# A change to a kernel

A Trainium2 kernel in raw Bass. Each change is traced through the code before it is run; then its result is given, and at the end why.

## The inputs

From the reference program:

~~~python
kernel_name = 'mk_xattn_ffn_d2_seqx_r8_a6fca3'
~~~

The reference program's inputs, by name, type and shape:

~~~text
x: float32 [8, 256, 128]
ctx_1024: float32 [8, 256, 128]
L0_xattn_Wq: float32 [128, 128]
L0_xattn_bq: float32 [128]
L0_xattn_Wk: float32 [128, 128]
L0_xattn_bk: float32 [128]
L0_xattn_Wv: float32 [128, 128]
L0_xattn_bv: float32 [128]
L0_xattn_Wo: float32 [128, 128]
L0_xattn_bo: float32 [128]
L0_ffn_w1: float32 [512, 128]
L0_ffn_b1: float32 [512]
L0_ffn_w2: float32 [128, 512]
L0_ffn_b2: float32 [128]
L1_xattn_wq: float32 [128, 128]
L1_xattn_bq: float32 [128]
L1_xattn_wk: float32 [128, 128]
L1_xattn_bk: float32 [128]
L1_xattn_wv: float32 [128, 128]
L1_xattn_bv: float32 [128]
L1_xattn_wo: float32 [128, 128]
L1_xattn_bo: float32 [128]
L1_ffn_gate_w: float32 [8, 128]
L1_ffn_expert_gate: float32 [8, 352, 128]
L1_ffn_expert_up: float32 [8, 352, 128]
L1_ffn_expert_down: float32 [8, 128, 352]
L1_ffn_shared_gate: float32 [352, 128]
L1_ffn_shared_up: float32 [352, 128]
L1_ffn_shared_down: float32 [128, 352]
~~~

## The kernel

This version passes the check below. Parts that the changes do not touch are left out, as marked.

~~~python
from contextlib import ExitStack
import numpy as np
import concourse.bass as bass
from concourse import mybir
F32 = mybir.dt.float32
F16 = mybir.dt.float16
BF16 = mybir.dt.bfloat16
U32 = mybir.dt.uint32
ALU = mybir.AluOpType
ACT = mybir.ActivationFunctionType
AX = mybir.AxisListType
P = 128
NB = 8
S = 256
D = 128
H = 16
HD = D // H
G = H // 2
NT = NB * S
TILES = NT // P
FF = 512
FT = FF // P
E = 8
NE = E + 1
FE = 352
FTE = [(0, 128), (128, 128), (256, 96)]
QP = 127.0
MIN_RANGE = 1e-6
LN_EPS = 1e-5
SM_SCALE = float(HD) ** -0.5
MAXROW = 64.0
ROUND = 12582912.0
T_K = -50
T_V = -45
T_X = -42
T_Q = -40
T_S = -24
T_MX = -6
T_AV = 5
T_O1 = 20
T_O2 = 24
T_OUT = 28
T_XT = 33
T_FIRST, T_LAST = T_K, 16 * (NB - 1) + T_XT + 1
def issued(offset, t, per=1):
    return per * min(NB, max(0, -((offset - t) // 16)))
def due(offset, t):
    m, r = divmod(t - offset, 16)
    return m if r == 0 and 0 <= m < NB else None
def head_of(k):
    half, j, c = k // 8, (k // 4) % 2, k % 4
    g = 4 * half + c
    return half, j, c, g, 2 * g + j
def layers(nc, io, out):
    ctx = ExitStack()
    with ctx:
        def sb(name, shape, dt=F32):
            return ctx.enter_context(nc.sbuf_tensor(name, shape, dt))
        def sem(name):
            return ctx.enter_context(nc.semaphore(name))
        ps = ctx.enter_context(nc.psum_tensor("ps", [P, 8, 512], F32))
        ps_st = [0, 1, 2]
        ps_s = [3, 4]
        AVB, BA, BB = 5, 6, 7
        x = sb("x", [P, TILES, D])
        xb = sb("xb", [P, 2, 2, D])
        xn = sb("xn", [P, 2, 2, D])
        xp = sb("xp", [P, 2, 2, D])
# ... lines 69 to 71 left out
        ident = sb("ident", [P, P])
# ... lines 73 to 88 left out
        QS = sb("QS", [P, 4, G, S], F16)
        KP = sb("KP", [P, 4, G, 2, S], F16)
        VA = sb("VA", [P, 4, 2, G * 80])
# ... lines 92 to 99 left out
        mv = sb("mv", [P, 2, 2, 2])
        sd = sb("sd", [P, 2, 2])
        rs = sb("rs", [P, 2, 2])
        st6p = sb("st6p", [P, 2, 2, 6])
        mvp = sb("mvp", [P, 2, 2, 2])
        sdp = sb("sdp", [P, 2, 2])
        rsp = sb("rsp", [P, 2, 2])
        neghalf = sb("neghalf", [P, 2])
        ones = sb("ones", [P, P])
# ... lines 109 to 117 left out
        hb = sb("hb", [P, FT, NT])
        hq = Pt[:, 0, :, :].rearrange("p a b -> p (a b)").bitcast(BF16).rearrange("p (f c t) -> p f c t", f=FT, c=2)
        w12 = hb[:, 0, 0:2 * FF]
        wst = sb("wst", [P, 2, 2 * FE])
        whi = sb("whi", [P, NE, 2 * FE], F16)
        wlo = sb("wlo", [P, NE, 2 * FE], F16)
        wd = hb[:, 1:3, :].rearrange("p a b -> p (a b)")[:, 0:NE * 3 * D].rearrange("p (e f d) -> p e f d", e=NE, f=3)
        gw = sb("gw", [P, E])
        xhi = hb[:, 0, 0:NT // 2].bitcast(F16)
        xlo = hb[:, 0, NT // 2:NT].bitcast(F16)
        rt_sb = hb[:, 3, :]
        lg, pr, t8, i8, oh0, oh1, comb = (rt_sb[:, P * i:P * i + P].rearrange("p (t e) -> p t e", e=E) for i in range(7))
        i8 = i8.bitcast(U32)
        oh = rt_sb[:, 4 * P:6 * P].rearrange("p (a t e) -> p a t e", a=2, e=E)
        i8f = rt_sb[:, 7 * P:7 * P + 2 * TILES].rearrange("p (t a) -> p t a", a=2)
        r1 = rt_sb[:, 8 * P:8 * P + TILES]
        r2 = rt_sb[:, 8 * P + TILES:8 * P + 2 * TILES]
        iota = sb("iota", [P, TILES, E])
        sg = Pt[:, :, :, :].rearrange("p a b c -> p (a b c)")[:, 3072:4096].rearrange("p (q t) -> p q t", q=2)
        hh = Pt[:, :, :, :].rearrange("p a b c -> p (a b c)")[:, 0:3072].rearrange("p (q f t) -> p q f t", q=2, f=3)
        in_w = sem("in_w")
        in_x = sem("in_x")
        in_wd = sem("in_wd")
        in_kp = sem("in_kp")
        in_e = [sem("in_e0"), sem("in_e1")]
        in_ctx = [sem("in_ctx0"), sem("in_ctx1")]
        memset_done = sem("memset_done")
# ... lines 145 to 155 left out
        s_mm = sem("s_mm"); s_max = sem("s_max"); mx_t = sem("mx_t"); negm_ev = sem("negm_ev")
        st_mm = sem("st_mm"); exp_done = sem("exp_done"); av_mm = sem("av_mm"); raw_ev = sem("raw_ev")
# ... lines 158 to 163 left out
        hq_a = sem("hq_a"); hq_b = sem("hq_b"); f2_mm = sem("f2_mm"); f2_ev = sem("f2_ev"); ffn_out = sem("ffn_out")
        e_hi = sem("e_hi"); e_lo = sem("e_lo")
        x2hi = sem("x2hi"); x2lo = sem("x2lo"); r_mm = sem("r_mm")
        rt = sem("rt")
        g_mm = sem("g_mm"); u_mm = sem("u_mm"); silu = sem("silu"); h_done = sem("h_done"); d_mm = sem("d_mm"); acc = sem("acc")
        stored = sem("stored")
        NW = 0
        block = ctx.enter_context(nc.Block())
        x_dram = io["x"].rearrange("b (a p) d -> p (b a) d", p=P)
        out_dram = out.rearrange("b (a p) d -> p (b a) d", p=P)
        weights = [
            (ident[:, :], io["c_ident"]), (cos[:, :], io["c_cos"]), (sin[:, :], io["c_sin"]),
            (w_at[:, :, :, :], io["w_at"]), (w_sw[:, :, :], io["w_sw"]),
            (b_at[:, :, :], io["b_at"]), (b_sw[:, :], io["b_sw"]),
            (bv[:, :, :], io["bv"].partition_broadcast(P)), (bo[:, :, :], io["bo"].partition_broadcast(P)),
            (w12, io["w12"]), (b1[:, :], io["b1"]), (b2[:, :], io["b2"].partition_broadcast(P)),
            (gw[:, :], io["gw"]),
            (iota[:, :, :], io["c_iota"].partition_broadcast(P)),
        ]
        ALL_W = 16 * len(weights)
        @block.sync
        def _(sp):
            for b in range(NB):
                if b < 2:
                    sp.dma_start(ctxT[:, b, :], io["ctxT"][b]).then_inc(in_ctx[b], 16)
            for dst, src in weights:
                sp.dma_start(dst, src).then_inc(in_w, 16)
            sp.dma_start(x[:, :, :], x_dram).then_inc(in_x, 16)
            for e in range(2):
                sp.dma_start(wst[:, e, :], io["wgu"][e]).then_inc(in_e[e], 16)
            sp.wait_ge(zero_done, 2)
            for i in range(4):
                sp.dma_start(KP[96:98, i], io["c_kp"]).then_inc(in_kp, 16)
            for L in range(2):
                if L == 1:
                    sp.wait_ge(hq_b, 16)
                    sp.dma_start(wd, io["wd"]).then_inc(in_wd, 16)
                for t in range(T_FIRST, T_LAST + 1):
                    m = due(T_K + 8, t)
                    if m is not None:
                        n = NB * L + m
                        if n + 2 < 2 * NB:
                            sp.wait_ge(k_mm, n + 1)
                            sp.wait_ge(v_mm, n + 1)
                            sp.dma_start(ctxT[:, n % 2, :], io["ctxT"][(n + 2) % NB]).then_inc(in_ctx[n % 2], 16)
                        if n >= 4:
                            sp.wait_ge(st_mm, H * (n - 3))
                        sp.wait_ge(k_hi, n + 1)
                        for r in range(2):
                            for j in range(2):
# ... lines 214 to 224 left out
                    if m is not None:
# ... lines 226 to 232 left out
                        for r in (1, 3):
                            sp.dma_start(QS[16 * r:16 * r + 16, n % 4, :, :], qlo[:, n % 2, :]).then_inc(qs_in[n % 4], 16)
                    m = due(T_MX + 1, t)
                    if m is not None:
                        n = NB * L + m
                        sp.wait_ge(negm_ev, n + 1)
                        sp.dma_start(QS[96:98, n % 4, :, :], negm[:, n % 2, :]).then_inc(m_in[n % 4], 16)
                    m = due(T_O1 + 4, t)
                    if m is not None and NB * L + m + 2 < NE:
                        n = NB * L + m
                        sp.wait_ge(e_lo, n + 1)
                        sp.dma_start(wst[:, n % 2, :], io["wgu"][n + 2]).then_inc(in_e[n % 2], 16)
            for c in range(4):
                sp.wait_ge(acc, NE * 16 - 12 + 4 * c)
                sp.dma_start(out_dram[:, 4 * c:4 * c + 4, :], x[:, 4 * c:4 * c + 4, :]).then_inc(stored, 16)
            sp.wait_ge(stored, 64)
        @block.gpsimd
        def _(pool):
            nc.gpsimd.memset(neghalf[:, :], -0.5).then_inc(memset_done, 1)
            nc.gpsimd.memset(ones[:, :], 1.0).then_inc(memset_done, 1)
            nc.gpsimd.memset(VA[:, :, :, :], 0.0).then_inc(memset_done, 1)
            va5 = VA[:, :, :, :].rearrange("p b k (g w) -> p (b k) g w", g=G)
            pool.wait_ge(memset_done, 3)
            nc.gpsimd.memset(va5[:, :, :, 16:17], 1.0).then_inc(memset_done, 1)
            nc.gpsimd.memset(va5[:, :, :, 49:50], 1.0).then_inc(memset_done, 1)
            def split_expert(e):
                pool.wait_ge(e_hi, e + 1)
                nc.gpsimd.tensor_tensor(wlo[:, e, :], wst[:, e % 2, :], whi[:, e, :], ALU.subtract).then_inc(e_lo, 1)
            def pre_norm(n):
                pool.wait_ge(pre_mv, 2 * (n + 1))
                if n >= 2:
                    pool.wait_ge(pre_n, 2 * (n - 1))
                nc.gpsimd.tensor_scalar(sd[:, n % 2, :], mv[:, n % 2, :, 1], LN_EPS, None, ALU.add).then_inc(pre_sd, 1)
                pool.wait_ge(pre_sd, n + 1)
                nc.gpsimd.tensor_tensor(rs[:, n % 2, :], sd[:, n % 2, :], neghalf[:, :], ALU.pow).then_inc(pre_rs, 1)
            def post_norm(n):
                pool.wait_ge(post_mv, 2 * (n + 1))
                if n >= 2:
                    pool.wait_ge(post_n, 2 * (n - 1))
                nc.gpsimd.tensor_scalar(sdp[:, n % 2, :], mvp[:, n % 2, :, 1], LN_EPS, None, ALU.add).then_inc(post_sd, 1)
                pool.wait_ge(post_sd, n + 1)
                nc.gpsimd.tensor_tensor(rsp[:, n % 2, :], sdp[:, n % 2, :], neghalf[:, :], ALU.pow).then_inc(post_rs, 1)
            pool.wait_ge(in_w, ALL_W)
            pool.wait_ge(in_x, 16)
            for L in range(2):
                if L == 1:
                    pool.wait_ge(ffn_out, 4)
                for t in range(T_FIRST, T_LAST + 1):
# ... lines 281 to 311 left out
                    if m is not None:
                        n = NB * L + m
                        if n >= 2:
                            pool.wait_ge(x_new, n - 1)
                        for a in range(2):
                            ins = nc.gpsimd.tensor_tensor(xb[:, n % 2, a, :], x[:, 2 * m + a, :], bo[:, L, :], ALU.add)
# ... lines 318 to 320 left out
                    m = due(T_OUT + 2, t)
                    if m is not None:
                        post_norm(NB * L + m)
            pool.wait_ge(stored, 64)
        @block.tensor
        def _(pe):
            mm = nc.tensor.matmul
            def spread_max(i):
                pe.wait_ge(gm_a, i + 1)
                if i:
                    pe.wait_ge(gm_s, i)
                pe.transpose(ps[0:1, BA, 0:P], g1[:, i:i + 1], ident[:, :]).then_inc(gm_t, 1)
                pe.wait_ge(gm_b, i + 1)
                mm(ps[:, BA, P:P + 1], ones[0:1, :], g1[0:1, 4 + i:5 + i], start=True, stop=True).then_inc(gm_bc, 1)
            pe.wait_ge(in_w, ALL_W)
            pe.wait_ge(memset_done, 5)
# ... lines 337 to 339 left out
            for L in range(2):
                for t in range(T_FIRST, T_LAST + 1):
# ... lines 342 to 486 left out
                    if m is not None:
                        n = NB * L + m
                        pe.wait_ge(post_n, 2 * (n + 1))
                        pe.wait_ge(v_ev, NB * L + issued(T_V, t))
                        pe.wait_ge(xt_ev, NB * L + issued(T_X, t))
                        pe.wait_ge(x_new, NB * L + issued(T_OUT, t))
                        pe.wait_ge(negm_ev, NB * L + issued(T_MX, t))
                        pe.wait_ge(onT_ev, NB * L + issued(T_O2, t))
                        for a in range(2):
                            ins = pe.transpose(ps[:, BB, P * a:P * a + P], xp[:, n % 2, a, :], ident[:, :])
                        ins.then_inc(post_t, 1)
                if L == 0:
                    spread_max(2)
                    for c in range(4):
                        for f in range(FT):
# ... lines 502 to 506 left out
                            mm(ps[:, ps_st[i % 2], :], w1q[:, P * f:P * f + P], xq[:, 512 * c:512 * c + 512],
                               start=True, stop=True).then_inc(f1_mm, 1)
                    spread_max(3)
                    for c in range(4):
# ... lines 511 to 513 left out
                        for a in range(4):
                            for f in range(FT):
                                ins = mm(ps[:, ps_s[c % 2], P * a:P * a + P], hq[:, f, c % 2, P * a:P * a + P],
                                         w2q[:, f, :], start=(f == 0), stop=(f == FT - 1))
                        ins.then_inc(f2_mm, 1)
            pe.wait_ge(post_ev, 2 * NB)
            for i in range(TILES):
                ins = mm(ps[:, BA, E * i:E * i + E], xT[:, P * i:P * i + P], gw[:, :], start=True, stop=True)
            ins.then_inc(r_mm, 1)
            pe.wait_ge(e_lo, NE)
            pe.wait_ge(x2lo, 4)
            pe.wait_ge(in_wd, 16)
            i = 0
            for q in range(4 * NE + 1):
                if q < 4 * NE:
                    e, c = divmod(q, 4)
                    for f, (f0, fn) in enumerate(FTE):
                        for gu, s_in, s_free in ((0, g_mm, silu), (1, u_mm, h_done)):
                            if i >= 2:
# ... lines 533 to 538 left out
                            mm(ps[0:fn, bank, :], wlo[:, e, w0:w0 + fn], xhi[:, cols],
                               start=False, stop=True).then_inc(s_in, 1)
                        i += 1
                if q >= 1:
                    p = q - 1
                    e = p // 4
                    pe.wait_ge(h_done, 3 * (p + 1))
                    if p >= 2:
                        pe.wait_ge(acc, 4 * (p - 1))
                    for a in range(4):
                        for f, (f0, fn) in enumerate(FTE):
                            ins = mm(ps[:, 4 + p % 2, P * a:P * a + P], hh[0:fn, p % 2, f, P * a:P * a + P],
                                     wd[0:fn, e, f, :], start=(f == 0), stop=(f == 2))
                    ins.then_inc(d_mm, 1)
        @block.scalar
        def _(act):
            A = nc.scalar.activation
            def split_expert(e):
                act.wait_ge(in_e[e % 2], 16 * (e // 2 + 1))
                A(whi[:, e, :], wst[:, e % 2, :], ACT.Identity).then_inc(e_hi, 1)
            act.wait_ge(in_w, ALL_W)
            for L in range(2):
# ... lines 561 to 649 left out
                if L == 0:
# ... lines 651 to 657 left out
                    for c in range(4):
                        for f in range(FT):
                            A(hb[:, f, 512 * c:512 * c + 512], hb[:, f, 512 * c:512 * c + 512], ACT.Copy,
                              scale=sc[:, 6:7], bias=ROUND).then_inc(hq_a, 1)
            act.wait_ge(post_ev, 2 * NB)
            for c in range(4):
                A(xhi[:, 512 * c:512 * c + 512], xT[:, 512 * c:512 * c + 512], ACT.Copy).then_inc(x2hi, 1)
            act.wait_ge(rt, 3)
            A(pr[:, :, :], lg[:, :, :], ACT.Exp).then_inc(rt, 1)
            i = 0
            for q in range(4 * NE):
                for f, (f0, fn) in enumerate(FTE):
                    act.wait_ge(g_mm, i + 1)
                    if i >= 2:
                        act.wait_ge(h_done, i - 1)
                    A(sg[0:fn, i % 2, :], ps[0:fn, i % 2, :], ACT.Silu).then_inc(silu, 1)
                    i += 1
        @block.vector
        def _(dve):
            V = nc.vector
            def norm_stats(n, src, st, mv_, s_st, s_mv, s_n):
                if n >= 2:
                    dve.wait_ge(s_n, 2 * (n - 1))
                for a in range(2):
                    V.bn_stats(st[:, n % 2, a, :], src(a)).then_inc(s_st, 1)
                for a in range(2):
                    dve.wait_ge(s_st, 2 * n + a + 1)
                    V.bn_aggr(mv_[:, n % 2, a, :], st[:, n % 2, a, :]).then_inc(s_mv, 1)
            def norm_rows(n, src, dst, mv_, r, s_rs, s_n):
                dve.wait_ge(s_rs, n + 1)
                for a in range(2):
                    V.tensor_scalar(dst[:, n % 2, a, :], src(a), mv_[:, n % 2, a, 0:1], r[:, n % 2, a:a + 1],
                                    ALU.subtract, ALU.mult).then_inc(s_n, 1)
            def global_max(i):
                dve.wait_ge(gm_t, i + 1)
                V.tensor_reduce(g1[0:1, 4 + i:5 + i], ps[0:1, BA, 0:P], AX.X, ALU.max).then_inc(gm_b, 1)
                dve.wait_ge(gm_bc, i + 1)
                V.tensor_scalar(sc[:, 8 + i:9 + i], ps[:, BA, P:P + 1], MIN_RANGE, None, ALU.max).then_inc(gm_s, 1)
                dve.wait_ge(gm_s, i + 1)
            chain = [0]
            def step(ins):
                chain[0] += 1
                ins.then_inc(w_abs, 1)
                dve.wait_ge(w_abs, chain[0])
# ... lines 702 to 716 left out
            for L in range(2):
                for t in range(T_FIRST, T_LAST + 1):
# ... lines 719 to 721 left out
                        def src(a, m=m):
                            return x[:, 2 * m + a, :]
# ... lines 724 to 739 left out
                    if m is not None:
                        n = NB * L + m
                        if n >= 2:
                            dve.wait_ge(xt_mm, n - 1)
                        def src(a, m=m):
                            return x[:, 2 * m + a, :]
                        norm_rows(n, src, xn, mv, rs, pre_rs, pre_n)
                    m, k = divmod(t - T_S, 16)
                    if 0 <= m < NB:
                        n = NB * L + m
                        i = H * n + k
                        g, a = k // 2, k % 2
                        dve.wait_ge(s_mm, i + 1)
                        if k == 0 and n >= 2:
                            dve.wait_ge(mx_t, n - 1)
                        V.tensor_reduce(mx[:, n % 2, a, g:H:G], ps[:, ps_s[i % 2], :].rearrange("p (j k) -> p j k", j=2),
                                        AX.X, ALU.max).then_inc(s_max, 1)
                    m = due(T_O1 + 1, t)
                    if m is not None:
# ... lines 759 to 776 left out
                    if m is not None:
# ... lines 778 to 782 left out
                        dve.wait_ge(x_new, n + 1)
                        def src(a, m=m):
                            return x[:, 2 * m + a, :]
                        norm_stats(n, src, st6p, mvp, post_st, post_mv, post_n)
                    m = due(T_OUT + 4, t)
                    if m is not None:
                        n = NB * L + m
                        if n >= 2:
                            dve.wait_ge(post_t, n - 1)
                            if n <= NB + 1:
                                dve.wait_ge(amax_done, min(n - 1, NB))
                        def src(a, m=m):
                            return x[:, 2 * m + a, :]
                        norm_rows(n, src, xp, mvp, rsp, post_rs, post_n)
                        if L == 0:
                            dve.wait_ge(post_n, 2 * (n + 1))
                            V.tensor_reduce(amax[:, m:m + 1], xp[:, n % 2, :, :].rearrange("p a d -> p (a d)"), AX.X, ALU.max,
                                            apply_absolute_value=True).then_inc(amax_done, 1)
                if L == 0:
                    dve.wait_ge(amax_done, NB)
                    V.tensor_reduce(g1[:, 2:3], amax[:, 0:NB], AX.X, ALU.max).then_inc(gm_a, 1)
                    global_max(2)
                    step(V.reciprocal(sc[:, 2:3], sc[:, 10:11]))
# ... lines 806 to 866 left out
            V.tensor_reduce(r1[:, :], lg[:, :, :], AX.X, ALU.max).then_inc(rt, 1)
            dve.wait_ge(rt, 2)
            V.tensor_tensor(lg[:, :, :], lg[:, :, :], r1[:, :].unsqueeze(2).to_broadcast(bc), ALU.subtract).then_inc(rt, 1)
            dve.wait_ge(rt, 4)
            step(V.tensor_reduce(r1[:, :], pr[:, :, :], AX.X, ALU.add))
            step(V.reciprocal(r2[:, :], r1[:, :]))
# ... lines 873 to 875 left out
            for i in range(TILES):
                ins = V.max_index(i8[:, i, :], t8[:, i, :], pr[:, i, :])
            step(ins)
            step(V.tensor_copy(i8f[:, :, :], i8[:, :, 0:2]))
            for a in range(2):
                ins = V.tensor_tensor(oh[:, a, :, :], iota[:, :, :], i8f[:, :, a].unsqueeze(2).to_broadcast(bc), ALU.is_equal)
            step(ins)
            step(V.tensor_tensor(oh[:, 0, :, :], oh[:, 0, :, :], oh[:, 1, :, :], ALU.add))
            step(V.tensor_tensor(pr[:, :, :], pr[:, :, :], oh[:, 0, :, :], ALU.mult))
            step(V.tensor_reduce(r1[:, :], pr[:, :, :], AX.X, ALU.add))
            step(V.tensor_scalar(r1[:, :], r1[:, :], 1e-20, None, ALU.add))
            step(V.reciprocal(r2[:, :], r1[:, :]))
            step(V.tensor_tensor(comb[:, :, :], pr[:, :, :], r2[:, :].unsqueeze(2).to_broadcast(bc), ALU.mult))
            i = 0
            for q in range(4 * NE + 1):
                if q < 4 * NE:
                    e, c = divmod(q, 4)
                    for f, (f0, fn) in enumerate(FTE):
                        dve.wait_ge(silu, i + 1)
                        dve.wait_ge(u_mm, i + 1)
                        if f == 0 and q >= 2:
                            dve.wait_ge(d_mm, q - 1)
                        V.tensor_tensor(hh[0:fn, q % 2, f, :], sg[0:fn, i % 2, :], ps[0:fn, 2 + i % 2, :],
                                        ALU.mult).then_inc(h_done, 1)
                        i += 1
                if q >= 1:
                    p = q - 1
                    e, c = divmod(p, 4)
                    dve.wait_ge(d_mm, p + 1)
                    if p >= 4:
                        dve.wait_ge(acc, 4 * (p - 3))
                    for a in range(4):
                        xs = x[:, 4 * c + a, :]
                        w = comb[:, 4 * c + a, e:e + 1] if e < E else 1.0
                        V.scalar_tensor_tensor(out=xs, in0=ps[:, 4 + p % 2, P * a:P * a + P], scalar=w, in1=xs,
                                               op0=ALU.mult, op1=ALU.add).then_inc(acc, 1)
def kernel(**inputs):
    import concourse.bacc as _bacc
    from concourse import mybir as _mybir
    from concourse.bass_utils import run_bass_kernel_spmd as _run
    a = {k: np.asarray(v) for k, v in inputs.items()}
    f32 = np.float32
    order = np.array([(2 * g + j) * HD + d for j in range(2) for d in range(HD) for g in range(G)])
    swapped = np.array([(2 * g + j) * HD + (d + HD // 2) % HD for j in range(2) for d in range(HD) for g in range(G)])
    w0 = {k: a[f"L0_xattn_W{k}"].T for k in "qkvo"}
    w1 = {k: a[f"L1_xattn_w{k}"] for k in "qkvo"}
    w_at = np.stack([np.stack([w["q"][:, order], w["k"][:, order], w["v"], w["o"]], 1) for w in (w0, w1)], 1)
    w_sw = np.stack([w0["q"][:, swapped], w0["k"][:, swapped]], 1)
    b = [{k: a[f"L{n}_xattn_b{k}"] for k in "qkvo"} for n in range(2)]
    b_at = np.stack([np.stack([c["q"][order], c["k"][order]], 1) for c in b], 1)
    b_sw = np.stack([b[0]["q"][swapped], b[0]["k"][swapped]], 1)
    inv = (1.0 / 10000.0 ** (np.arange(0, HD, 2, dtype=f32) / f32(HD))).astype(f32)
    ang = np.outer(np.arange(S, dtype=f32), inv).astype(f32)
    dd = np.array([d for _ in range(2) for d in range(HD) for _ in range(G)])
    cos = np.cos(ang)[:, dd % (HD // 2)].T.astype(f32)
    sin = (np.sin(ang)[:, dd % (HD // 2)].T * np.where(dd < HD // 2, -1, 1)[:, None]).astype(f32)
    kp = np.zeros((2, G, 2, S), np.float16)
    kp[0, :, 0] = MAXROW
    kp[1, :, 1] = MAXROW
    gate = np.concatenate([a["L1_ffn_expert_gate"], a["L1_ffn_shared_gate"][None]])
    up = np.concatenate([a["L1_ffn_expert_up"], a["L1_ffn_shared_up"][None]])
    down = np.concatenate([a["L1_ffn_expert_down"], a["L1_ffn_shared_down"][None]])
    wgu = np.concatenate([gate, up], 1).transpose(0, 2, 1)
    wd = np.zeros((P, NE, 3, D), f32)
    for f, (f0, fn) in enumerate(FTE):
        wd[:fn, :, f] = down[:, :, f0:f0 + fn].transpose(2, 0, 1)
    arrays = {
        "x": a["x"],
        "ctxT": a["ctx_1024"].transpose(0, 2, 1),
        "w_at": w_at, "w_sw": w_sw, "b_at": b_at, "b_sw": b_sw,
        "bv": np.stack([c["v"] for c in b]), "bo": np.stack([c["o"] for c in b]),
        "w12": np.concatenate([a["L0_ffn_w1"].T, a["L0_ffn_w2"].T.reshape(FT, P, D).transpose(1, 0, 2).reshape(P, FF)], 1),
        "b1": a["L0_ffn_b1"].reshape(FT, P).T, "b2": a["L0_ffn_b2"],
        "wgu": wgu, "wd": wd, "gw": a["L1_ffn_gate_w"].T,
        "c_ident": np.eye(P, dtype=f32), "c_cos": cos, "c_sin": sin, "c_kp": kp,
        "c_iota": np.tile(np.arange(E, dtype=f32), (TILES, 1)),
    }
    nc = _bacc.Bacc("TRN2", target_bir_lowering=False, num_devices=1)
    feeds, io = {}, {}
    for name, v in arrays.items():
        v = np.ascontiguousarray(v)
        feeds[f"in_{name}"] = v
        io[name] = nc.dram_tensor(f"in_{name}", v.shape, _mybir.dt.from_np(v.dtype), kind="ExternalInput").ap()
    out = nc.dram_tensor("out_0", (NB, S, D), F32, kind="ExternalOutput").ap()
    layers(nc, io, out)
    r = _run(nc, [feeds], core_ids=[0])
    return r.results[0]["out_0"]
~~~

## The check

Each version is built for the chip and then run in the instruction-level simulator with its race detector on. The run must end, and the outputs must be finite and agree with the reference within bounds. A version can fail by a data race, a semaphore race, a deadlock, NaN or inf, wrong values, a read of memory that it has not written, or a refusal by the build. The simulator fills memory that was never written with NaN and refuses most reads of bytes that still belong to an earlier tile.

## Change 1, to the kernel above

~~~diff
--- before.py
+++ after.py
@@ -24,6 +24,9 @@
 NE = E + 1
 FE = 352
 FTE = [(0, 128), (128, 128), (256, 96)]
+ROW = D + 2
+SLOTS = 2 * NT // P + E - 1
+RING = 8
 QP = 127.0
 MIN_RANGE = 1e-6
 LN_EPS = 1e-5
@@ -121,23 +124,50 @@
         wst = sb("wst", [P, 2, 2 * FE])
         whi = sb("whi", [P, NE, 2 * FE], F16)
         wlo = sb("wlo", [P, NE, 2 * FE], F16)
-        wd = hb[:, 1:3, :].rearrange("p a b -> p (a b)")[:, 0:NE * 3 * D].rearrange("p (e f d) -> p e f d", e=NE, f=3)
+        kp32 = KP[:, :, :, :, :].rearrange("p b g j t -> p (b g j t)").bitcast(F32)
+        qs32 = QS[:, :, :, :].rearrange("p b g t -> p (b g t)").bitcast(F32)
+        hb32 = hb[:, :, :].rearrange("p f t -> p (f t)")
+        wd = kp32[:, 0:NE * 3 * D].rearrange("p (e f d) -> p e f d", e=NE, f=3)
+        ytok = kp32[:, 3456:3456 + TILES * 2 * D].rearrange("p (t k d) -> p t k d", t=TILES, k=2)
+        yb = kp32[:, 7552:7936].rearrange("p (b d) -> p b d", b=3)
+        xh = kp32[:, 7936:8064].bitcast(F16).rearrange("p (b t) -> p b t", b=2)
+        xl = kp32[:, 8064:8192].bitcast(F16).rearrange("p (b t) -> p b t", b=2)
+        xhi = qs32[:, 0:NT // 2].bitcast(F16)
+        xlo = qs32[:, NT // 2:NT].bitcast(F16)
+        ht = qs32[:, 2440:2440 + 2 * FE].rearrange("p (b f) -> p b f", b=2)
+        hT = qs32[:, 3144:3144 + 6 * P].rearrange("p (b f t) -> p b f t", b=2, f=3)
+        rows = hb32[:, 0:RING * ROW].rearrange("p (b c) -> p b c", b=RING)
+        XR = hb32[:, 0:2 * TILES * ROW].rearrange("p (k t c) -> p k t c", k=2, t=TILES)
         gw = sb("gw", [P, E])
-        xhi = hb[:, 0, 0:NT // 2].bitcast(F16)
-        xlo = hb[:, 0, NT // 2:NT].bitcast(F16)
-        rt_sb = hb[:, 3, :]
-        lg, pr, t8, i8, oh0, oh1, comb = (rt_sb[:, P * i:P * i + P].rearrange("p (t e) -> p t e", e=E) for i in range(7))
+        rt_sb = hb32[:, 4224:8192]
+        lg, pr, t8, i8, oh0, oh1, cum, slot, tmp, cnt, big = (
+            rt_sb[:, P * i:P * i + P].rearrange("p (t e) -> p t e", e=E) for i in range(11))
         i8 = i8.bitcast(U32)
         oh = rt_sb[:, 4 * P:6 * P].rearrange("p (a t e) -> p a t e", a=2, e=E)
-        i8f = rt_sb[:, 7 * P:7 * P + 2 * TILES].rearrange("p (t a) -> p t a", a=2)
-        r1 = rt_sb[:, 8 * P:8 * P + TILES]
-        r2 = rt_sb[:, 8 * P + TILES:8 * P + 2 * TILES]
-        iota = sb("iota", [P, TILES, E])
+        r0 = 11 * P
+        i8f = rt_sb[:, r0:r0 + 32].rearrange("p (t a) -> p t a", a=2)
+        r1 = rt_sb[:, r0 + 32:r0 + 48]
+        r2 = rt_sb[:, r0 + 48:r0 + 64]
+        tot = rt_sb[:, r0 + 64:r0 + 72]
+        b_a = rt_sb[:, r0 + 72:r0 + 80]
+        b_b = rt_sb[:, r0 + 80:r0 + 88]
+        b_c = rt_sb[:, r0 + 88:r0 + 96]
+        slot_u = rt_sb[:, r0 + 96:r0 + 128].rearrange("p (k t) -> p k t", k=2).bitcast(U32)
+        selh = rt_sb[:, 12 * P:12 * P + P // 2].bitcast(F16)
+        cmp_ = rt_sb[:, 13 * P:13 * P + SLOTS * E].rearrange("p (i e) -> p i e", e=E)
+        exf = rt_sb[:, 17 * P:17 * P + SLOTS]
+        exu = rt_sb[:, 18 * P:18 * P + SLOTS].bitcast(U32)
+        dst_u = sb("dst_u", [P, 4], U32)
+        iota = hb32[:, 7168:7296].rearrange("p (t e) -> p t e", e=E)
+        tokd = hb32[:, 7296:7328].rearrange("p (k t) -> p k t", k=2)
+        tri = hb32[:, 7328:7456].bitcast(F16).rearrange("p (a c) -> p a c", a=2)
+        tile0 = hb32[:, 7456:7456 + SLOTS * E].rearrange("p (i e) -> p i e", e=E)
         sg = Pt[:, :, :, :].rearrange("p a b c -> p (a b c)")[:, 3072:4096].rearrange("p (q t) -> p q t", q=2)
         hh = Pt[:, :, :, :].rearrange("p a b c -> p (a b c)")[:, 0:3072].rearrange("p (q f t) -> p q f t", q=2, f=3)
         in_w = sem("in_w")
         in_x = sem("in_x")
         in_wd = sem("in_wd")
+        in_tab = sem("in_tab")
         in_kp = sem("in_kp")
         in_e = [sem("in_e0"), sem("in_e1")]
         in_ctx = [sem("in_ctx0"), sem("in_ctx1")]
@@ -164,13 +194,23 @@
         hq_a = sem("hq_a"); hq_b = sem("hq_b"); f2_mm = sem("f2_mm"); f2_ev = sem("f2_ev"); ffn_out = sem("ffn_out")
         e_hi = sem("e_hi"); e_lo = sem("e_lo")
         x2hi = sem("x2hi"); x2lo = sem("x2lo"); r_mm = sem("r_mm")
-        rt = sem("rt")
+        rt = sem("rt"); r_sel = sem("r_sel"); r_pre = sem("r_pre"); r_slot = sem("r_slot"); r_exp = sem("r_exp")
+        xr_copy = sem("xr_copy"); filled = sem("filled"); sent = sem("sent")
+        row_in = [sem(f"row_in{i}") for i in range(RING)]
+        a_t = sem("a_t"); a_hi = sem("a_hi"); a_lo = sem("a_lo"); b_mm = sem("b_mm"); b_silu = sem("b_silu"); b_h = sem("b_h")
+        c_t = sem("c_t"); c_ev = sem("c_ev"); d2_mm = sem("d2_mm"); d2_ev = sem("d2_ev"); d2_idx = sem("d2_idx")
+        back = [sem(f"back{i}") for i in range(3)]
+        y_in = [sem(f"y_in{c}") for c in range(4)]; y_sum = sem("y_sum")
         g_mm = sem("g_mm"); u_mm = sem("u_mm"); silu = sem("silu"); h_done = sem("h_done"); d_mm = sem("d_mm"); acc = sem("acc")
         stored = sem("stored")
         NW = 0
+        def post_rows(n, a):
+            return xp[:, n % 2, a, :] if n < NB else XR[:, 0, 2 * (n - NB) + a, 2:ROW]
         block = ctx.enter_context(nc.Block())
         x_dram = io["x"].rearrange("b (a p) d -> p (b a) d", p=P)
         out_dram = out.rearrange("b (a p) d -> p (b a) d", p=P)
+        rows_dram = nc.dram_tensor("rows", [SLOTS * P, ROW], F32).ap()
+        y_dram = nc.dram_tensor("y_rows", [2 * NT + SLOTS * P, D], F32).ap()
         weights = [
             (ident[:, :], io["c_ident"]), (cos[:, :], io["c_cos"]), (sin[:, :], io["c_sin"]),
             (w_at[:, :, :, :], io["w_at"]), (w_sw[:, :, :], io["w_sw"]),
@@ -178,8 +218,9 @@
             (bv[:, :, :], io["bv"].partition_broadcast(P)), (bo[:, :, :], io["bo"].partition_broadcast(P)),
             (w12, io["w12"]), (b1[:, :], io["b1"]), (b2[:, :], io["b2"].partition_broadcast(P)),
             (gw[:, :], io["gw"]),
-            (iota[:, :, :], io["c_iota"].partition_broadcast(P)),
         ]
+        tables = [(iota, io["c_iota"].partition_broadcast(P)), (tokd, io["c_tokd"]), (tri, io["c_tri"]),
+                  (tile0, io["c_tile0"].partition_broadcast(P))]
         ALL_W = 16 * len(weights)
         @block.sync
         def _(sp):
@@ -191,13 +232,15 @@
             sp.dma_start(x[:, :, :], x_dram).then_inc(in_x, 16)
             for e in range(2):
                 sp.dma_start(wst[:, e, :], io["wgu"][e]).then_inc(in_e[e], 16)
+            sp.dma_start(rows_dram, io["c_fill"]).then_inc(filled, 16)
             sp.wait_ge(zero_done, 2)
             for i in range(4):
                 sp.dma_start(KP[96:98, i], io["c_kp"]).then_inc(in_kp, 16)
             for L in range(2):
                 if L == 1:
                     sp.wait_ge(hq_b, 16)
-                    sp.dma_start(wd, io["wd"]).then_inc(in_wd, 16)
+                    for dst, src in tables:
+                        sp.dma_start(dst, src).then_inc(in_tab, 16)
                 for t in range(T_FIRST, T_LAST + 1):
                     m = due(T_K + 8, t)
                     if m is not None:
@@ -242,8 +285,23 @@
                         n = NB * L + m
                         sp.wait_ge(e_lo, n + 1)
                         sp.dma_start(wst[:, n % 2, :], io["wgu"][n + 2]).then_inc(in_e[n % 2], 16)
+            sp.wait_ge(st_mm, 2 * NB * H)
+            sp.wait_ge(s_mm, 2 * NB * H)
+            sp.dma_start(wd, io["wd"]).then_inc(in_wd, 16)
+            sp.wait_ge(sent, 16 * 2 * TILES)
+            for i in range(SLOTS):
+                if i >= RING:
+                    sp.wait_ge(a_t, i - RING + 1)
+                    sp.wait_ge(d2_ev, i - RING + 1)
+                    sp.wait_ge(d2_idx, i - RING + 1)
+                sp.dma_start(rows[:, i % RING, :], rows_dram[P * i:P * i + P, :]).then_inc(row_in[i % RING], 16)
+            for b in range(3):
+                sp.wait_ge(back[b], 16 * len(range(b, SLOTS, 3)))
             for c in range(4):
-                sp.wait_ge(acc, NE * 16 - 12 + 4 * c)
+                sp.dma_start(ytok[:, 4 * c:4 * c + 4, :, :], y_dram[0:2 * NT, :].rearrange(
+                    "(t p k) d -> p t k d", p=P, k=2)[:, 4 * c:4 * c + 4]).then_inc(y_in[c], 16)
+            for c in range(4):
+                sp.wait_ge(y_sum, 2 * c + 2)
                 sp.dma_start(out_dram[:, 4 * c:4 * c + 4, :], x[:, 4 * c:4 * c + 4, :]).then_inc(stored, 16)
             sp.wait_ge(stored, 64)
         @block.gpsimd
@@ -321,6 +379,23 @@
                     m = due(T_OUT + 2, t)
                     if m is not None:
                         post_norm(NB * L + m)
+                    m = due(T_XT, t)
+                    if m is not None and L == 1:
+                        pool.wait_ge(post_n, 2 * (NB + m + 1))
+                        nc.gpsimd.tensor_scalar(XR[:, 1, 2 * m:2 * m + 2, 2:ROW], XR[:, 0, 2 * m:2 * m + 2, 2:ROW],
+                                                1.0, 0.0, ALU.mult, ALU.add).then_inc(xr_copy, 1)
+            pool.wait_ge(filled, 16)
+            pool.wait_ge(xr_copy, NB)
+            pool.wait_ge(r_slot, 1)
+            for t in range(TILES):
+                for k in range(2):
+                    pool.indirect_dma_start(rows_dram, bass.IndirectOffsetOnAxis(ap=slot_u[:, k, t:t + 1], axis=0),
+                                            XR[:, k, t, :], None).then_inc(sent, 16)
+            for i in range(SLOTS):
+                pool.wait_ge(d2_ev, i + 1)
+                pool.wait_ge(d2_idx, i + 1)
+                pool.indirect_dma_start(y_dram, bass.IndirectOffsetOnAxis(ap=dst_u[:, i % 4:i % 4 + 1], axis=0),
+                                        yb[:, i % 3, :], None).then_inc(back[i % 3], 16)
             pool.wait_ge(stored, 64)
         @block.tensor
         def _(pe):
@@ -493,7 +568,7 @@
                         pe.wait_ge(negm_ev, NB * L + issued(T_MX, t))
                         pe.wait_ge(onT_ev, NB * L + issued(T_O2, t))
                         for a in range(2):
-                            ins = pe.transpose(ps[:, BB, P * a:P * a + P], xp[:, n % 2, a, :], ident[:, :])
+                            ins = pe.transpose(ps[:, BB, P * a:P * a + P], post_rows(n, a), ident[:, :])
                         ins.then_inc(post_t, 1)
                 if L == 0:
                     spread_max(2)
@@ -520,13 +595,18 @@
             for i in range(TILES):
                 ins = mm(ps[:, BA, E * i:E * i + E], xT[:, P * i:P * i + P], gw[:, :], start=True, stop=True)
             ins.then_inc(r_mm, 1)
+            pe.wait_ge(in_tab, 64)
+            pe.wait_ge(r_sel, 1)
+            mm(ps[:, BB, 0:P], tri[:, 0, :], selh, start=True, stop=True)
+            mm(ps[:, BB, P:2 * P], tri[:, 1, :], selh, start=True, stop=True).then_inc(r_pre, 1)
             pe.wait_ge(e_lo, NE)
             pe.wait_ge(x2lo, 4)
             pe.wait_ge(in_wd, 16)
+            e = E
             i = 0
-            for q in range(4 * NE + 1):
-                if q < 4 * NE:
-                    e, c = divmod(q, 4)
+            for q in range(5):
+                if q < 4:
+                    c = q
                     for f, (f0, fn) in enumerate(FTE):
                         for gu, s_in, s_free in ((0, g_mm, silu), (1, u_mm, h_done)):
                             if i >= 2:
@@ -541,15 +621,65 @@
                         i += 1
                 if q >= 1:
                     p = q - 1
-                    e = p // 4
                     pe.wait_ge(h_done, 3 * (p + 1))
                     if p >= 2:
-                        pe.wait_ge(acc, 4 * (p - 1))
+                        pe.wait_ge(acc, p - 1)
                     for a in range(4):
                         for f, (f0, fn) in enumerate(FTE):
                             ins = mm(ps[:, 4 + p % 2, P * a:P * a + P], hh[0:fn, p % 2, f, P * a:P * a + P],
                                      wd[0:fn, e, f, :], start=(f == 0), stop=(f == 2))
                     ins.then_inc(d_mm, 1)
+            pe.wait_ge(acc, 4)
+            pe.wait_ge(r_exp, 1)
+            expert = {}
+            wd_flat = wd.rearrange("p e f d -> p (e f d)")
+            whi_flat = whi[:, :, :].rearrange("p e f -> p (e f)")
+            wlo_flat = wlo[:, :, :].rearrange("p e f -> p (e f)")
+            def a_step(i):
+                pe.wait_ge(row_in[i % RING], 16 * (i // RING + 1))
+                if i >= 2:
+                    pe.wait_ge(a_lo, i - 1)
+                pe.transpose(ps[:, 6 + i % 2, 0:P], rows[:, i % RING, 2:ROW], ident[:, :]).then_inc(a_t, 1)
+            def b_step(i):
+                expert[i] = e = pe.value_load(exu[0:1, i:i + 1], min_val=0, max_val=E - 1)
+                pe.wait_ge(a_hi, i + 1)
+                if i >= 2:
+                    pe.wait_ge(b_h, i - 1)
+                g, u = ps[:, 2 * (i % 2), 0:FE], ps[:, 2 * (i % 2) + 1, 0:FE]
+                off = e * (2 * FE)
+                mm(g, xh[:, i % 2, :], whi_flat[:, bass.ds(off, FE)], start=True, stop=False)
+                mm(g, xh[:, i % 2, :], wlo_flat[:, bass.ds(off, FE)], start=False, stop=False)
+                mm(u, xh[:, i % 2, :], whi_flat[:, bass.ds(off + FE, FE)], start=True, stop=False)
+                mm(u, xh[:, i % 2, :], wlo_flat[:, bass.ds(off + FE, FE)], start=False, stop=False)
+                pe.wait_ge(a_lo, i + 1)
+                mm(g, xl[:, i % 2, :], whi_flat[:, bass.ds(off, FE)], start=False, stop=True)
+                mm(u, xl[:, i % 2, :], whi_flat[:, bass.ds(off + FE, FE)], start=False, stop=True).then_inc(b_mm, 1)
+            def c_step(i):
+                pe.wait_ge(b_h, i + 1)
+                if i >= 1:
+                    pe.wait_ge(c_ev, i)
+                for f, (f0, fn) in enumerate(FTE):
+                    ins = pe.transpose(ps[0:fn, 4, P * f:P * f + P], ht[:, i % 2, f0:f0 + fn], ident[:, :])
+                ins.then_inc(c_t, 1)
+            def d_step(i):
+                pe.wait_ge(c_ev, i + 1)
+                if i >= 1:
+                    pe.wait_ge(d2_ev, i)
+                off = expert[i] * (3 * D)
+                for f, (f0, fn) in enumerate(FTE):
+                    ins = mm(ps[:, 5, 0:D], hT[0:fn, i % 2, f, :], wd_flat[0:fn, bass.ds(off + f * D, D)],
+                             start=(f == 0), stop=(f == 2))
+                ins.then_inc(d2_mm, 1)
+            a_step(0)
+            for i in range(SLOTS + 2):
+                if i + 1 < SLOTS:
+                    a_step(i + 1)
+                if i < SLOTS:
+                    b_step(i)
+                if 1 <= i <= SLOTS:
+                    c_step(i - 1)
+                if i >= 2:
+                    d_step(i - 2)
         @block.scalar
         def _(act):
             A = nc.scalar.activation
@@ -660,18 +790,38 @@
                             A(hb[:, f, 512 * c:512 * c + 512], hb[:, f, 512 * c:512 * c + 512], ACT.Copy,
                               scale=sc[:, 6:7], bias=ROUND).then_inc(hq_a, 1)
             act.wait_ge(post_ev, 2 * NB)
+            act.wait_ge(st_mm, 2 * NB * H)
             for c in range(4):
                 A(xhi[:, 512 * c:512 * c + 512], xT[:, 512 * c:512 * c + 512], ACT.Copy).then_inc(x2hi, 1)
             act.wait_ge(rt, 3)
             A(pr[:, :, :], lg[:, :, :], ACT.Exp).then_inc(rt, 1)
             i = 0
-            for q in range(4 * NE):
+            for q in range(4):
                 for f, (f0, fn) in enumerate(FTE):
                     act.wait_ge(g_mm, i + 1)
                     if i >= 2:
                         act.wait_ge(h_done, i - 1)
                     A(sg[0:fn, i % 2, :], ps[0:fn, i % 2, :], ACT.Silu).then_inc(silu, 1)
                     i += 1
+            act.wait_ge(h_done, 12)
+            def hi(i):
+                act.wait_ge(a_t, i + 1)
+                if i >= 2:
+                    act.wait_ge(b_mm, i - 1)
+                A(xh[:, i % 2, :], ps[:, 6 + i % 2, 0:P], ACT.Copy).then_inc(a_hi, 1)
+            hi(0)
+            for i in range(SLOTS + 2):
+                if i + 1 < SLOTS:
+                    hi(i + 1)
+                if i < SLOTS:
+                    act.wait_ge(b_mm, i + 1)
+                    A(sg[:, i % 2, 0:FE], ps[:, 2 * (i % 2), 0:FE], ACT.Silu).then_inc(b_silu, 1)
+                if 1 <= i <= SLOTS:
+                    act.wait_ge(c_t, i)
+                    if i >= 3:
+                        act.wait_ge(d2_mm, i - 2)
+                    A(hT[:, (i - 1) % 2, 0:2, :], ps[:, 4, 0:2 * P].rearrange("p (f t) -> p f t", f=2), ACT.Copy)
+                    A(hT[0:96, (i - 1) % 2, 2, :], ps[0:96, 4, 2 * P:3 * P], ACT.Copy).then_inc(c_ev, 1)
         @block.vector
         def _(dve):
             V = nc.vector
@@ -686,7 +836,7 @@
             def norm_rows(n, src, dst, mv_, r, s_rs, s_n):
                 dve.wait_ge(s_rs, n + 1)
                 for a in range(2):
-                    V.tensor_scalar(dst[:, n % 2, a, :], src(a), mv_[:, n % 2, a, 0:1], r[:, n % 2, a:a + 1],
+                    V.tensor_scalar(dst(n, a), src(a), mv_[:, n % 2, a, 0:1], r[:, n % 2, a:a + 1],
                                     ALU.subtract, ALU.mult).then_inc(s_n, 1)
             def global_max(i):
                 dve.wait_ge(gm_t, i + 1)
@@ -743,7 +893,7 @@
                             dve.wait_ge(xt_mm, n - 1)
                         def src(a, m=m):
                             return x[:, 2 * m + a, :]
-                        norm_rows(n, src, xn, mv, rs, pre_rs, pre_n)
+                        norm_rows(n, src, lambda n, a: xn[:, n % 2, a, :], mv, rs, pre_rs, pre_n)
                     m, k = divmod(t - T_S, 16)
                     if 0 <= m < NB:
                         n = NB * L + m
@@ -791,9 +941,11 @@
                             dve.wait_ge(post_t, n - 1)
                             if n <= NB + 1:
                                 dve.wait_ge(amax_done, min(n - 1, NB))
+                        if n == NB:
+                            dve.wait_ge(f2_mm, 4)
                         def src(a, m=m):
                             return x[:, 2 * m + a, :]
-                        norm_rows(n, src, xp, mvp, rsp, post_rs, post_n)
+                        norm_rows(n, src, post_rows, mvp, rsp, post_rs, post_n)
                         if L == 0:
                             dve.wait_ge(post_n, 2 * (n + 1))
                             V.tensor_reduce(amax[:, m:m + 1], xp[:, n % 2, :, :].rearrange("p a d -> p (a d)"), AX.X, ALU.max,
@@ -876,20 +1028,53 @@
             for i in range(TILES):
                 ins = V.max_index(i8[:, i, :], t8[:, i, :], pr[:, i, :])
             step(ins)
-            step(V.tensor_copy(i8f[:, :, :], i8[:, :, 0:2]))
-            for a in range(2):
-                ins = V.tensor_tensor(oh[:, a, :, :], iota[:, :, :], i8f[:, :, a].unsqueeze(2).to_broadcast(bc), ALU.is_equal)
+            step(V.tensor_copy(i8f, i8[:, :, 0:2]))
+            dve.wait_ge(in_tab, 64)
+            for k in range(2):
+                ins = V.tensor_tensor(oh[:, k, :, :], iota[:, :, :], i8f[:, :, k].unsqueeze(2).to_broadcast(bc), ALU.is_equal)
             step(ins)
-            step(V.tensor_tensor(oh[:, 0, :, :], oh[:, 0, :, :], oh[:, 1, :, :], ALU.add))
-            step(V.tensor_tensor(pr[:, :, :], pr[:, :, :], oh[:, 0, :, :], ALU.mult))
-            step(V.tensor_reduce(r1[:, :], pr[:, :, :], AX.X, ALU.add))
-            step(V.tensor_scalar(r1[:, :], r1[:, :], 1e-20, None, ALU.add))
-            step(V.reciprocal(r2[:, :], r1[:, :]))
-            step(V.tensor_tensor(comb[:, :, :], pr[:, :, :], r2[:, :].unsqueeze(2).to_broadcast(bc), ALU.mult))
+            V.tensor_tensor(selh.rearrange("p (t e) -> p t e", e=E), oh[:, 0, :, :], oh[:, 1, :, :], ALU.add).then_inc(r_sel, 1)
+            step(V.tensor_tensor(r1, t8[:, :, 0], t8[:, :, 1], ALU.add))
+            step(V.tensor_scalar(r1, r1, 1e-20, None, ALU.add))
+            step(V.reciprocal(r2, r1))
+            for k in range(2):
+                V.tensor_tensor(XR[:, k, :, 1], t8[:, :, k], r2, ALU.mult)
+                ins = V.tensor_copy(XR[:, k, :, 0], tokd[:, k, :])
+            step(ins)
+            dve.wait_ge(r_pre, 1)
+            step(V.tensor_copy(cnt, ps[:, BB, P:2 * P].rearrange("p (t e) -> p t e", e=E)))
+            bufs = (cnt, big)
+            for n_, sh in enumerate((1, 2, 4, 8)):
+                a_, b_ = bufs[n_ % 2], bufs[1 - n_ % 2]
+                V.tensor_copy(b_[:, 0:sh, :], a_[:, 0:sh, :])
+                step(V.tensor_tensor(b_[:, sh:TILES, :], a_[:, sh:TILES, :], a_[:, 0:TILES - sh, :], ALU.add))
+            step(V.tensor_scalar(b_a, cnt[:, TILES - 1, :], 1.0 / P, (P - 1.0) / P - 0.5 + 0.5 / P, ALU.mult, ALU.add))
+            step(V.tensor_scalar(b_a, b_a, ROUND, None, ALU.add))
+            step(V.tensor_scalar(b_a, b_a, ROUND, float(P), ALU.subtract, ALU.mult))
+            src_, dst_ = b_a, b_b
+            for sh in (1, 2, 4):
+                V.tensor_copy(dst_[:, 0:sh], src_[:, 0:sh])
+                step(V.tensor_tensor(dst_[:, sh:E], src_[:, sh:E], src_[:, 0:E - sh], ALU.add))
+                src_, dst_ = dst_, (b_c if src_ is b_a else src_)
+            ends = src_
+            step(V.tensor_tensor(cmp_, tile0[:, :, :], ends.unsqueeze(1).to_broadcast([P, SLOTS, E]), ALU.is_ge))
+            step(V.tensor_reduce(exf, cmp_, AX.X, ALU.add))
+            V.tensor_scalar(exu, exf, E - 1.0, None, ALU.min).then_inc(r_exp, 1)
+            step(V.memset(tot[:, 0:1], 0.0))
+            step(V.tensor_copy(tot[:, 1:E], ends[:, 0:E - 1]))
+            step(V.tensor_tensor(slot, ps[:, BB, 0:P].rearrange("p (t e) -> p t e", e=E),
+                                 tot.unsqueeze(1).to_broadcast(bc), ALU.add))
+            step(V.tensor_tensor(slot[:, 1:TILES, :], slot[:, 1:TILES, :], cnt[:, 0:TILES - 1, :], ALU.add))
+            for k in range(2):
+                step(V.tensor_tensor(tmp, oh[:, k, :, :], slot, ALU.mult))
+                step(V.tensor_reduce(r1, tmp, AX.X, ALU.add))
+                ins = V.tensor_copy(slot_u[:, k, :], r1)
+                if k == 0:
+                    step(ins)
+            ins.then_inc(r_slot, 1)
             i = 0
-            for q in range(4 * NE + 1):
-                if q < 4 * NE:
-                    e, c = divmod(q, 4)
+            for q in range(5):
+                if q < 4:
                     for f, (f0, fn) in enumerate(FTE):
                         dve.wait_ge(silu, i + 1)
                         dve.wait_ge(u_mm, i + 1)
@@ -899,16 +1084,40 @@
                                         ALU.mult).then_inc(h_done, 1)
                         i += 1
                 if q >= 1:
-                    p = q - 1
-                    e, c = divmod(p, 4)
-                    dve.wait_ge(d_mm, p + 1)
-                    if p >= 4:
-                        dve.wait_ge(acc, 4 * (p - 3))
-                    for a in range(4):
-                        xs = x[:, 4 * c + a, :]
-                        w = comb[:, 4 * c + a, e:e + 1] if e < E else 1.0
-                        V.scalar_tensor_tensor(out=xs, in0=ps[:, 4 + p % 2, P * a:P * a + P], scalar=w, in1=xs,
-                                               op0=ALU.mult, op1=ALU.add).then_inc(acc, 1)
+                    c = q - 1
+                    dve.wait_ge(d_mm, c + 1)
+                    V.tensor_tensor(x[:, 4 * c:4 * c + 4, :], ps[:, 4 + c % 2, :].rearrange("p (a d) -> p a d", a=4),
+                                    x[:, 4 * c:4 * c + 4, :], ALU.add).then_inc(acc, 1)
+            def lo(i):
+                dve.wait_ge(a_hi, i + 1)
+                if i >= 2:
+                    dve.wait_ge(b_mm, i - 1)
+                V.tensor_tensor(xl[:, i % 2, :], ps[:, 6 + i % 2, 0:P], xh[:, i % 2, :], ALU.subtract).then_inc(a_lo, 1)
+                if i >= 4:
+                    dve.wait_ge(back[(i - 4) % 3], 16 * ((i - 4) // 3 + 1))
+                V.tensor_copy(dst_u[:, i % 4:i % 4 + 1], rows[:, i % RING, 0:1]).then_inc(d2_idx, 1)
+            lo(0)
+            for i in range(SLOTS + 2):
+                if i + 1 < SLOTS:
+                    lo(i + 1)
+                if i < SLOTS:
+                    dve.wait_ge(b_silu, i + 1)
+                    if i >= 2:
+                        dve.wait_ge(c_t, i - 1)
+                    V.tensor_tensor(ht[:, i % 2, :], sg[:, i % 2, 0:FE], ps[:, 2 * (i % 2) + 1, 0:FE], ALU.mult).then_inc(b_h, 1)
+                if i >= 2:
+                    p = i - 2
+                    dve.wait_ge(d2_mm, p + 1)
+                    if p >= 3:
+                        dve.wait_ge(back[p % 3], 16 * (p // 3))
+                    V.tensor_scalar(yb[:, p % 3, :], ps[:, 5, 0:D], rows[:, p % RING, 1:2], None, ALU.mult).then_inc(d2_ev, 1)
+            for c in range(4):
+                dve.wait_ge(y_in[c], 16)
+                for k in range(2):
+                    if k:
+                        dve.wait_ge(y_sum, 2 * c + 1)
+                    V.tensor_tensor(x[:, 4 * c:4 * c + 4, :], x[:, 4 * c:4 * c + 4, :], ytok[:, 4 * c:4 * c + 4, k, :],
+                                    ALU.add).then_inc(y_sum, 1)
 def kernel(**inputs):
     import concourse.bacc as _bacc
     from concourse import mybir as _mybir
@@ -948,6 +1157,12 @@
         "b1": a["L0_ffn_b1"].reshape(FT, P).T, "b2": a["L0_ffn_b2"],
         "wgu": wgu, "wd": wd, "gw": a["L1_ffn_gate_w"].T,
         "c_ident": np.eye(P, dtype=f32), "c_cos": cos, "c_sin": sin, "c_kp": kp,
+        "c_tri": np.stack([np.triu(np.ones((P, P)), 1), np.ones((P, P))], 1).astype(np.float16),
+        "c_tile0": np.tile((P * np.arange(SLOTS, dtype=f32))[:, None], (1, E)),
+        "c_tokd": (2 * (P * np.arange(TILES)[None, None, :] + np.arange(P)[:, None, None])
+                   + np.arange(2)[None, :, None]).astype(f32),
+        "c_fill": np.concatenate([2 * NT + np.arange(SLOTS * P, dtype=f32)[:, None],
+                                  np.zeros((SLOTS * P, ROW - 1), f32)], 1),
         "c_iota": np.tile(np.arange(E, dtype=f32), (TILES, 1)),
     }
     nc = _bacc.Bacc("TRN2", target_bir_lowering=False, num_devices=1)
~~~

### Trace

1. Diff, in order.
- Constants: ROW=130, SLOTS=2·2048/128+7=39, RING=8.
- Views: wd, ytok, yb, xh, xl move onto KP; xhi, xlo, ht, hT onto QS; rows, XR, router scratch and tables onto hb. dst_u is new, the iota tensor goes.
- New semaphores; `post_rows`; two DRAM tensors.
- SP: fill, tables, late wd load, row ring, ytok loads, output wait.
- Pool: copy of XR, 32 scatters, 39 scatters back.
- PE: XR transposes, two prefix matmuls, shared expert only, then a/b/c/d steps.
- ACT: st_mm wait, 4 shared trips, hi/silu/hT.
- DVE: norm destination, slot arithmetic, shared add, slot loop, final sums.
- Host: c_tri, c_tile0, c_tokd, c_fill.

2. Do the views overlap? KP is 8192 fp32 words: wd 0–3456, ytok to 7552, yb to 7936, xh to 8064, xl to 8192. QS is 4096: xhi to 1024, xlo to 2048, ht 2440–3144, hT to 3912. hb is 8192: XR 0–4160; scratch starts at 4224; exu ends at 4224+2304+39=6567; tables 7168–7768. Only rows (0–1040) and XR share words. SBUF does not grow.

3. Are KP and QS still in use when reused? SP waits `st_mm` and `s_mm` at 2·8·16=256 before loading wd. ACT waits st_mm 256 before xhi; the skill's PSUM page says matmuls complete in program order, and st_mm's negm input depends on the score maxima, so earlier score reads are done. xh and xl follow a_t, which follows row_in and so SP's waits. xlo's writer is left out; its input is xhi.

4. Is hb free for XR and the tables? Tables go after `sp.wait_ge(hq_b, 16)`, the gate the old wd load into hb used; at n=8 DVE adds `dve.wait_ge(f2_mm, 4)`, after all quantised rows were consumed. PE transposes XR after post_n; Pool copies XR[:,0] after post_n 2(8+m+1), issued one tick after the norm. No cycle: post_rs(m) comes from Pool at T_OUT+2, before T_XT.

5. Rows over XR: could a row load overwrite a scatter's source? SP waits `sent` at 16·32=512, all increments of all 32 scatters, and the DMA page says the full count means landed. The Pool copies are behind `xr_copy` 8 before any scatter. Closed.

6. Slot arithmetic. tri[:,0] is triu(ones,1), so out[m] sums k<m: exclusive prefix. tri[:,1] gives tile totals. The second start=True in BB clears bits, not data, so columns 0–128 stay. The scan with shifts 1,2,4,8 goes cnt→big→cnt→big→cnt and ends in cnt, as used. Rounding: count 128q gives q+0.496→q; 128q+1 gives q+0.504→q+1; 128q+127 gives q+1.488→q+1. Correct ceiling, at most 39 tiles in all. Buffers for ends: b_a→b_b→b_c→b_b; the last source b_c differs from the destination. Expert i counts ends ≤128i, clipped to 7. slot adds start, prefix and cnt of earlier tiles. Each dependent step passes `step`.

7. Weights and indices: t8 columns 0 and 1 over their sum equal the old masked normalisation. tokd[p,k,t]=2(128t+p)+k matches "(t p k) d". Padding rows carry 2·2048+slot, zero data, zero weight; every one of rows 0–4095 of y_dram is written once, and only those are read. `filled` precedes the scatters.

8. Row ring. i=0–7 load freely; i=8 waits a_t, d2_ev, d2_idx ≥1, i.e. row 0 fully consumed (data, weight, index). PE waits row_in[0]≥32 for i=8. i=38 waits 31. One DMA per semaphore in flight. Closed.

9. PE/ACT/DVE loop. Bank 6+i%2: a_step(2) waits a_lo 1, and lo(0) itself follows a_hi. Is DVE reading that bank beside ACT? No: lo waits a_hi. Banks 0–3: b_step(2) waits b_h 1, which follows silu 0 and the u read. Bank 4: c_step(1) waits c_ev 1. Bank 5: d_step(1) waits d2_ev 1. On entry, `acc` 4 and r_exp close the shared phase and the DVE reads of BA and BB.

10. SBUF double buffers. xh(2) and xl(2) wait b_mm 1. sg(2) follows b_mm 3, which needs b_h 1. ht(2) waits c_t 1. hT: at ACT i=3, slot 2 is written after d2_mm 1. yb: p=3 waits back[0] 16. dst_u: lo(4) waits back[0] 16, scatter 0. At i=38, lo(38) waits back[34%3=1] ≥16·12=192, scatter 34, the twelfth there.

11. Cycle? DVE trip i needs lo(i+1): a_hi i+2 from ACT trip i after a_t i+2 from PE trip i, whose a_step(i+1) needs a_lo i from DVE trip i−2. PE c_step(i−1) needs b_h i, DVE trip i−1; d_step(i−2) needs c_ev i−1, ACT trip i−1. lo(i+1)'s back wait needs d2_ev of i−3, DVE trip i−1. Trips 39 and 40 only drain: c_step(38) and d_step(37), then d_step(38). Each need points backward or within the trip in order.

12. back increments: 13 per semaphore; increments i and i+3 cannot coexist since yb(i+3) waits for scatter i. SP waits 208 each before ytok. Final sums: y_sum 1..8, second add waits 2c+1, SP waits 2c+2.

13. Removed blocks: the old acc counting 4 per tile becomes one; PE's `acc` p−1 for p≥2 frees bank 4+p%2. Waits e_lo, x2lo, in_wd remain. Operands: Pool touches no PSUM; the new matmuls' outputs are 352 or 128 columns within a bank; hT partitions 96–127 of f=2 are never read since fn=96. exu is loaded on PE behind r_exp. Register pressure of 39 `value_load`s depends on the builder; the printed lines show no limit broken.

14. The riskiest new access is the row ring laid over XR, closed by `sp.wait_ge(sent, 16 * 2 * TILES)`; next is the dst_u reuse, closed by the back wait. No fault was found in the printed lines, so a pass is forecast, with residual risk in dynamic slices and left-out lines.

Verdict before the run: it passes the check (chance of passing: 80 in 100).

### Result

The version passed the check.

## Why change 1 passed

A near version deadlocked:

~~~text
DeadlockException: Deadlock detected!
simulate(): machine quiescent with 5 timeline(s) still parked — deadlock:
  Core 0: SP waits for DVE, DVE waits for ACT, ACT waits for PE, PE waits for SP.
  Core 0: SP is stuck at I-458 (EventSemaphore, just before kernel.py:296): d2_ev (Sem210) is 0 and must be >= 1. DVE I-9904 (TensorScalarPtr, kernel.py:1112) would add 1, but comes 5 instructions after I-9897, where DVE is stuck; 38 more instructions would add to it.
[cut]
~~~

From that version to this one (the hunks that bear on the fault; one other is left out):

~~~diff
--- before.py
+++ after.py
@@ -27,4 +27,5 @@
 ROW = D + 2
 SLOTS = 2 * NT // P + E - 1
+RING = 8
 QP = 127.0
 MIN_RANGE = 1e-6
@@ -134,7 +135,7 @@
         xhi = qs32[:, 0:NT // 2].bitcast(F16)
         xlo = qs32[:, NT // 2:NT].bitcast(F16)
-        xs = qs32[:, 2048:2048 + 3 * ROW].rearrange("p (b c) -> p b c", b=3)
         ht = qs32[:, 2440:2440 + 2 * FE].rearrange("p (b f) -> p b f", b=2)
         hT = qs32[:, 3144:3144 + 6 * P].rearrange("p (b f t) -> p b f t", b=2, f=3)
+        rows = hb32[:, 0:RING * ROW].rearrange("p (b c) -> p b c", b=RING)
         XR = hb32[:, 0:2 * TILES * ROW].rearrange("p (k t c) -> p k t c", k=2, t=TILES)
         gw = sb("gw", [P, E])
@@ -290,9 +291,9 @@
             sp.wait_ge(sent, 16 * 2 * TILES)
             for i in range(SLOTS):
-                if i >= 3:
-                    sp.wait_ge(a_t, i - 2)
-                    sp.wait_ge(d2_ev, i - 2)
-                    sp.wait_ge(d2_idx, i - 2)
-                sp.dma_start(xs[:, i % 3, :], rows_dram[P * i:P * i + P, :]).then_inc(row_in[i % 3], 16)
+                if i >= RING:
+                    sp.wait_ge(a_t, i - RING + 1)
+                    sp.wait_ge(d2_ev, i - RING + 1)
+                    sp.wait_ge(d2_idx, i - RING + 1)
+                sp.dma_start(rows[:, i % RING, :], rows_dram[P * i:P * i + P, :]).then_inc(row_in[i % RING], 16)
             for b in range(3):
                 sp.wait_ge(back[b], 16 * len(range(b, SLOTS, 3)))
@@ -636,8 +637,8 @@
             wlo_flat = wlo[:, :, :].rearrange("p e f -> p (e f)")
             def a_step(i):
-                pe.wait_ge(row_in[i % 3], 16 * (i // 3 + 1))
+                pe.wait_ge(row_in[i % RING], 16 * (i // RING + 1))
                 if i >= 2:
                     pe.wait_ge(a_lo, i - 1)
-                pe.transpose(ps[:, 6 + i % 2, 0:P], xs[:, i % 3, 2:ROW], ident[:, :]).then_inc(a_t, 1)
+                pe.transpose(ps[:, 6 + i % 2, 0:P], rows[:, i % RING, 2:ROW], ident[:, :]).then_inc(a_t, 1)
             def b_step(i):
                 expert[i] = e = pe.value_load(exu[0:1, i:i + 1], min_val=0, max_val=E - 1)
@@ -1095,5 +1096,5 @@
                 if i >= 4:
                     dve.wait_ge(back[(i - 4) % 3], 16 * ((i - 4) // 3 + 1))
-                V.tensor_copy(dst_u[:, i % 4:i % 4 + 1], xs[:, i % 3, 0:1]).then_inc(d2_idx, 1)
+                V.tensor_copy(dst_u[:, i % 4:i % 4 + 1], rows[:, i % RING, 0:1]).then_inc(d2_idx, 1)
             lo(0)
             for i in range(SLOTS + 2):
@@ -1110,5 +1111,5 @@
                     if p >= 3:
                         dve.wait_ge(back[p % 3], 16 * (p // 3))
-                    V.tensor_scalar(yb[:, p % 3, :], ps[:, 5, 0:D], xs[:, p % 3, 1:2], None, ALU.mult).then_inc(d2_ev, 1)
+                    V.tensor_scalar(yb[:, p % 3, :], ps[:, 5, 0:D], rows[:, p % RING, 1:2], None, ALU.mult).then_inc(d2_ev, 1)
             for c in range(4):
                 dve.wait_ge(y_in[c], 16)
~~~

The place most likely to break is the cycle from the row ring through the software pipeline. DVE trip `i` runs `lo(i + 1)` before it scales and increments `d2_ev` for `p = i - 2`, so row 0 is released in trip 2, after `lo(3)`.

In the near version SP holds back row 3 until `d2_ev` is 1 (`if i >= 3`, `sp.wait_ge(d2_ev, i - 2)`). `lo(3)` needs `a_hi` 4, that needs `a_t` 4, and that transpose needs row 3. The message states this ring: SP waits for DVE, DVE for ACT, ACT for PE, PE for SP. SP sees `d2_ev` at 0 needing 1; DVE I-9904, which would add 1, comes 5 instructions after the stuck I-9897.

With `RING = 8`, row `i` waits for `d2_ev` at `i - 7`, that is slot `i - 8`, scaled in trip `i - 6`. `lo(i)` runs in trip `i - 1`, five trips later. The rule comes from the code: the release must precede the `lo` that needs the row, so by this count 4 slots suffice (not run).

The larger ring lies over `XR`. `sp.wait_ge(sent, 16 * 2 * TILES)` keeps it off the 32 scatters' sources; the DMA skill page says the full count means the data landed.

On a chip. No chip run of this version is shown, and a pass in the simulator leaves that open.

The trace in hindsight. The forecast was right. Step 8 came closest, with "i=8 waits a_t, d2_ev, d2_idx ≥1", but it checked overwriting only. Step 11 listed the cycle's edges and left out PE's `row_in` wait through SP to `d2_ev`, the edge that deadlocked the near version; its conclusion still holds, since that edge points five trips back.

Step 6 is false in "Each dependent step passes `step`": `V.tensor_copy(b_[:, 0:sh, :], a_[:, 0:sh, :])` carries no increment, and the next shift reads its output; only the `tensor_tensor` after it is stepped. The same holds for `dst_[:, 0:sh]`.

Step 3 rested on a left-out writer of `xlo`. Step 13 miscounts in "the old acc counting 4 per tile becomes one": the old loop added one per 128-row tile of `x`, four per chunk of four tiles, and the new one adds one per chunk. The pass settles for the simulator the doubts of steps 13 and 14 about registers and dynamic slices.

To carry over. When a ring feeds a loop that fetches ahead, compare the trip that releases a slot with the trip whose earlier instruction needs the slot's next row. Include the loading queue's wait in the cycle check, not only the overwrite check.
